# A change to a kernel

A Trainium2 kernel in raw Bass. Each change is traced through the code before it is run; then its result is given, and at the end why.

## The inputs

The reference program's inputs, by name, type and shape:

~~~text
L0_attn_x: float32 [2, 1024, 128]
L0_attn_ln_scale: float32 [128]
L0_attn_ln_bias: float32 [128]
L0_attn_wq: float32 [128, 128]
L0_attn_wk: float32 [128, 128]
L0_attn_wv: float32 [128, 128]
L0_ffn_gate_W: float32 [128, 8]
L0_ffn_W1: float32 [8, 128, 64]
L0_ffn_b1: float32 [8, 64]
L0_ffn_W2: float32 [8, 64, 128]
L0_ffn_b2: float32 [8, 128]
L0_ffn_Ws1: float32 [128, 64]
L0_ffn_bs1: float32 [64]
L0_ffn_Ws2: float32 [64, 128]
L0_ffn_bs2: float32 [128]
L0_ffn_route_scale: float32 []
L1_attn_Wq: float32 [128, 1024]
L1_attn_Wk: float32 [128, 512]
L1_attn_Wv: float32 [128, 512]
L1_attn_Wo: float32 [1024, 128]
L1_ffn_scale: float32 [128]
L1_ffn_gate_w: float32 [16, 128]
L1_ffn_gate_b: float32 [16]
L1_ffn_mlp1_w: float32 [16, 256, 128]
L1_ffn_mlp1_b: float32 [16, 256]
L1_ffn_mlp2_w: float32 [16, 128, 128]
L1_ffn_mlp2_b: float32 [16, 128]
~~~

## The kernel

This version passes the check below. Parts that the changes do not touch are left out, as marked.

~~~python
import math
from contextlib import ExitStack
import concourse.bass as bass
from concourse import mybir
F32 = mybir.dt.float32
BF16 = mybir.dt.bfloat16
F32R = mybir.dt.float32r
I32 = mybir.dt.int32
GUESS = float(0x5F3759DF)
ALU = mybir.AluOpType
ACT = mybir.ActivationFunctionType
AX_X = mybir.AxisListType.X
P = 128
B, S, D = 2, 1024, 128
T = B * S
NT = T // P
TB = S // P
CH = 512
NCH = T // CH
H0, HD0 = 16, 8
NPAIR = B * H0 // 2
NST = 6 * HD0
H1, KV1, D1 = 8, 4, 128
GQ = H1 // KV1
# ... lines 25 to 35 left out
    def __init__(self, engine, sem):
        self.engine, self.sem, self.n = engine, sem, 0
    def after(self, instruction):
        self.n += 1
        instruction.then_inc(self.sem, 1)
        self.engine.wait_ge(self.sem, self.n)
class Moments:
    def __init__(self, sb, name):
        self.raw = sb(f"{name}_raw", [P, NT, 6])
        self.both = sb(f"{name}_both", [P, NT, 2])
        self.of_root = sb(f"{name}_of_root", [P, NT])
        self.root = sb(f"{name}_root", [P, NT])
        self.inverse = sb(f"{name}_inverse", [P, NT])
        self.mean, self.variance = self.both[:, :, 0], self.both[:, :, 1]
def find_moments(dve, chain, src, moments):
    for tile in range(NT):
        last = dve.bn_stats(moments.raw[:, tile, :], src[:, tile, :])
    chain.after(last)
    for tile in range(NT):
        last = dve.bn_aggr(moments.both[:, tile, :], moments.raw[:, tile, :])
    chain.after(last)
def normalise(dve, chain, dst, src, moments, eps, root_asked, root_given, turn, ready=None):
    find_moments(dve, chain, src, moments)
    dve.tensor_scalar(moments.of_root[:, :], moments.variance, eps, None, ALU.add).then_inc(root_asked, 1)
    dve.wait_ge(root_given, turn + 1)
    chain.after(dve.reciprocal(moments.inverse[:, :], moments.root[:, :]))
    for tile in range(NT):
        last = dve.tensor_scalar(dst[:, tile, :], src[:, tile, :], moments.both[:, tile, 0:1], moments.inverse[:, tile:tile + 1],
                                 ALU.subtract, ALU.mult)
        if ready is not None and tile % 4 == 3:
            last.then_inc(ready, 1)
    if ready is None:
        chain.after(last)
def take_root(act, moments, root_asked, root_given, turn):
    act.wait_ge(root_asked, turn + 1)
    act.activation(moments.root[:, :], moments.of_root[:, :], ACT.Sqrt).then_inc(root_given, 1)
def transpose_tiles(pe, dst_bank, src, identity, chunk):
    for c in range(CH // P):
        last = pe.transpose(dst_bank[:, c * P:(c + 1) * P], src[:, chunk * (CH // P) + c, :], identity)
    return last
def inverse_root(dve, chain, out, value, work):
    chain.after(dve.tensor_scalar(work.bitcast(I32), value.bitcast(I32), 1, None, ALU.logical_shift_right))
    chain.after(dve.tensor_scalar(out.bitcast(I32), work.bitcast(I32), -1.0, GUESS, ALU.mult, ALU.add))
    chain.after(dve.tensor_scalar(value, value, -0.5, None, ALU.mult))
    for _ in range(3):
        chain.after(dve.tensor_tensor(work, out, out, ALU.mult))
        chain.after(dve.tensor_tensor(work, work, value, ALU.mult))
        chain.after(dve.scalar_tensor_tensor(out=out, in0=work, scalar=1.5, in1=out, op0=ALU.add, op1=ALU.mult))
QB = 4
class FirstMixture:
    def __init__(self, nc, ctx):
        def sb(name, shape, dt=F32):
            return ctx.enter_context(nc.sbuf_tensor(name, shape, dt))
        self.NP, self.NU, self.pad = E0 * F0 // P, E0 * F0 // P + 1, E0 + 8 - K0
        self.inT = sb("m0_inT", [P, T])
        self.moments = Moments(sb, "m0_token")
# ... lines 92 to 102 left out
        self.identity16 = sb("m0_identity16", [P, P], BF16)
# ... lines 104 to 132 left out
        of = slice(b * TB, (b + 1) * TB)
        return dve.tensor_scalar(self.moments.of_root[:, of], self.moments.variance[:, of], 1e-5, None, ALU.add)
    def find_inverse(self, dve, chain, b):
        of = slice(b * TB, (b + 1) * TB)
        inverse_root(dve, chain, self.moments.inverse[:, of], self.moments.of_root[:, of], self.moments.root[:, of])
    def normalise(self, dve, normed, x, c):
        for tile in range(4 * c, 4 * c + 4):
            last = dve.tensor_scalar(normed[:, tile, :], x[:, tile, :], self.moments.both[:, tile, 0:1],
                                     self.moments.inverse[:, tile:tile + 1], ALU.subtract, ALU.mult)
        return last
# ... lines 143 to 147 left out
    def score(self, act, gate_bank, b):
        of = slice(b * TB, (b + 1) * TB)
        return act.activation(self.weight[:, of, :], gate_bank[:, 0:TB * E0].rearrange("p (t e) -> p t e", e=E0), ACT.Exp, scale=-1.0)
    def rank(self, dve, chain, b):
        of, tiles = slice(b * TB, (b + 1) * TB), range(b * TB, (b + 1) * TB)
# ... lines 153 to 161 left out
        of, tiles = slice(b * TB, (b + 1) * TB), range(b * TB, (b + 1) * TB)
# ... lines 163 to 167 left out
    def weigh(self, dve, chain, b):
        of = slice(b * TB, (b + 1) * TB)
# ... lines 170 to 173 left out
        chain.after(dve.tensor_tensor(w, w, self.total[:, 1, of].unsqueeze(2).broadcast_to([P, TB, E0]), ALU.mult))
        chain.after(dve.tensor_copy(self.parts[:, of, 0, :], w))
# ... lines 176 to 190 stand in the diff
        self.w2 = t.rope[:, 2:4, :].rearrange("p a (e f) -> p (a e) f", f=D)
        self.raw, self.both = sb("m1_raw", [P, NT, 6]), sb("m1_both", [P, NT, 2])
        self.of_root, self.work, self.inverse = (sb(f"m1_{name}", [P, B, 2, TB]) for name in ("of_root", "work", "inverse"))
# ... lines 194 to 210 left out
        of, rows = slice(g * self.LOADED, (g + 1) * self.LOADED), slice(g * self.LOADED * P, (g + 1) * self.LOADED * P)
        return self.w1[:, of, :], d["L1_ffn_mlp1_w"][rows, :].rearrange("(e p) f -> p e f", p=P)
    def down_load(self, d, g):
        of, rows = slice(g * self.LOADED, (g + 1) * self.LOADED), slice(g * self.LOADED * P, (g + 1) * self.LOADED * P)
        return self.w2[:, of, :], d["L1_ffn_mlp2_w"][rows, :].rearrange("(e p) f -> p e f", p=P)
    def take_stats(self, dve, x, tiles):
        for tile in tiles:
            last = dve.bn_stats(self.raw[:, tile, :], x[:, tile, :])
        return last
    def aggregate(self, dve, chain, b):
        for tile in range(b * TB, (b + 1) * TB):
            last = dve.bn_aggr(self.both[:, tile, :], self.raw[:, tile, :])
        chain.after(last)
    def find_values(self, dve, chain, b):
        of = slice(b * TB, (b + 1) * TB)
        chain.after(dve.tensor_scalar(self.of_root[:, b, 0, :], self.both[:, of, 1], 1e-5, None, ALU.add))
        chain.after(dve.scalar_tensor_tensor(out=self.of_root[:, b, 1, :], in0=self.of_root[:, b, 0, :], scalar=1e-5,
                                             in1=self.both[:, of, 1], op0=ALU.mult, op1=ALU.add))
# ... lines 229 to 237 left out
        chain.after(dve.scalar_tensor_tensor(out=out, in0=work, scalar=1.5, in1=out, op0=ALU.add, op1=ALU.mult))
    def find_second_root(self, dve, chain, b):
        of = slice(b * TB, (b + 1) * TB)
# ... lines 241 to 243 left out
    def normalise(self, engine, x, tile):
        b, k = divmod(tile, TB)
        return engine.tensor_scalar(self.normed[:, tile, :], x[:, tile, :], self.both[:, tile, 0:1],
                                    self.inverse[:, b, 1, k:k + 1], ALU.subtract, ALU.mult)
    def add_input(self, engine, x, tile):
        return engine.scalar_tensor_tensor(out=x[:, tile, :], in0=self.normed[:, tile, :], scalar=self.second_root[:, tile:tile + 1],
                                           in1=x[:, tile, :], op0=ALU.mult, op1=ALU.add)
    def raise_in(self, act, bank, c):
        return act.activation(self.in_part[0][:, c * CH:(c + 1) * CH], bank, ACT.Copy, scale=self.scaleT[:, 0:1])
    def lower_in(self, dve, bank, c):
        cols = slice(c * CH, (c + 1) * CH)
        return dve.scalar_tensor_tensor(out=self.in_part[1][:, cols], in0=bank, scalar=self.scaleT[:, 0:1],
                                        in1=self.in_part[0][:, cols].bitcast(F32), op0=ALU.mult, op1=ALU.subtract)
    def gate(self, pe, bank, tile):
        cols, of = slice(tile * P, (tile + 1) * P), slice(tile % TB * E1, (tile % TB + 1) * E1)
# ... lines 259 to 262 left out
        of = slice(b * TB, (b + 1) * TB)
# ... lines 264 to 266 left out
        of = slice(b * TB, (b + 1) * TB)
# ... lines 268 to 277 left out
        of = slice(b * TB, (b + 1) * TB)
# ... lines 279 to 281 left out
        of = slice(b * TB, (b + 1) * TB)
        chain.after(dve.tensor_scalar(self.marked[:, of, 0:E1], self.marked[:, of, 0:E1], HIGH, None, ALU.is_equal))
    def exponentiate(self, act, b):
        of = slice(b * TB, (b + 1) * TB)
        return act.activation(self.powers[:, of, :], self.weight[:, of, :], ACT.Exp)
    def add_powers(self, dve, chain, b):
        of = slice(b * TB, (b + 1) * TB)
# ... lines 289 to 292 left out
        of = slice(b * TB, (b + 1) * TB)
# ... lines 294 to 329 left out
    ctx = ExitStack()
    with ctx:
        def sb(name, shape, dt=F32):
            return ctx.enter_context(nc.sbuf_tensor(name, shape, dt))
        def ps(name, shape):
            return ctx.enter_context(nc.psum_tensor(name, shape, F32))
        def sem(name):
            return ctx.enter_context(nc.semaphore(name))
        normed = t.normed0
        affine = sb("l0_affine", [P, 2, D])
        normedT = sb("l0_normedT", [P, T])
        moments = Moments(sb, "l0_token")
# ... lines 342 to 352 left out
        inverse = sb("inverse", [P, 2, TB])
# ... lines 354 to 363 left out
        w_in = sem("w_in")
        dve_step, root_asked, root_given = sem("dve_step"), sem("root_asked"), sem("root_given")
        normed_ready, tr_ready, tr_out = sem("normed_ready"), sem("tr_ready"), sem("tr_out")
# ... lines 367 to 375 left out
        filled, freed, joined, high_ready = sem("filled"), sem("freed"), sem("joined"), sem("high_ready")
        score_ready, prob_ready, used = sem("score_ready"), sem("prob_ready"), sem("used")
        heads_ready, inverse_ready = sem("heads_ready"), sem("inverse_ready")
# ... lines 379 to 547 left out
                def normalise_chunk(c):
                    for tile in range(4 * c, 4 * c + 4):
                        last = dve.tensor_scalar(normed[:, tile, :], t.x[:, tile, :], moments.both[:, tile, 0:1],
                                                 moments.inverse[:, tile:tile + 1], ALU.subtract, ALU.mult)
                    last.then_inc(normed_ready, 1)
# ... lines 553 to 844 left out
        last = dve.max(out=top[:, tile, :], in_=padded[:, tile, 0:experts])
# ... lines 846 to 848 left out
        last = dve.match_replace(out=marked[:, tile, :], in_to_replace=wanted[:, tile, :],
                                 in_values=padded[:, tile, :], imm_value=HIGH)
    chain.after(last)
    chain.after(dve.tensor_scalar(marked[:, :, 0:experts], marked[:, :, 0:experts], HIGH, None, ALU.is_equal))
def split_weights(dve, chain, weight, parts, rest):
# ... lines 854 to 856 left out
    return dve.tensor_tensor(parts[:, :, 2, :], rest[0], parts[:, :, 1, :], ALU.subtract)
def add_heads(dve, t, b, first, last):
    of = slice(first * HD0, last * HD0)
# ... lines 860 to 866 stand in the diff
        def sb(name, shape, dt=F32):
            return ctx.enter_context(nc.sbuf_tensor(name, shape, dt))
        def ps(name, shape, dt=F32):
            return ctx.enter_context(nc.psum_tensor(name, shape, dt))
        def sem(name):
            return ctx.enter_context(nc.semaphore(name))
# ... lines 873 to 877 left out
        hid_bank = [ps(f"m0_hid{i}", [P, CH]) for i in range(2)]
        wgt_bank = [ps(f"m0_wgt{i}", [P, CH]) for i in range(2)]
        sum_bank, turn_bank = ps("m0_sum", [P, CH]), ps("m0_turn", [P, NT // 4, D])
        spare = ps("m0_spare", [P, CH])
        part_bank = ps("m0_part", [3 * E0, CH], BF16)
        dve_step = sem("dve_step")
        normed_ready, tr_ready, tr_out = sem("normed_ready"), sem("tr_ready"), sem("tr_out")
        gate_ready, prob_ready = sem("gate_ready"), sem("prob_ready")
# ... lines 886 to 895 stand in the diff
                def take_parts(c):
                    cols = slice(c * CH, (c + 1) * CH)
                    dve.wait_ge(partT_ready, c + 1)
                    dve.tensor_copy(weightT[:, cols], part_bank[:, :]).then_inc(partT_out, 1)
                def add(c):
# ... lines 901 to 928 left out
                add(0)
                take_parts(3)
# ... lines 931 to 938 stand in the diff
                for c in range(NCH):
# ... lines 940 to 945 stand in the diff
                    m = ORDER[j]
                    act.wait_ge(hid_ready, c * NU + (j + 1))
                    if m < NP0:
                        wait_from(act, weighed_ready, c * NP0 + (m + 1 - NP0))
# ... lines 950 to 967 left out
                for c in range(1, NCH):
                    leave(c - 1)
                    if c == 1:
                        act.wait_ge(gate_ready, 2)
                        m0.score(act, spare, 1).then_inc(prob_ready, 1)
# ... lines 973 to 979 stand in the diff
                    m = ORDER[j]
                    wait_from(pe, act_ready, c * NU + (j - 1 if j else 0))
                    w = m0.w1[:, m, :, :].rearrange("p e f -> p (e f)") if m < NP0 else m0.ws1[:, :]
                    pe.matmul(hid_bank[j % 2][:, :], w, m0.inT[:, c * CH:(c + 1) * CH], start=True, stop=True).then_inc(hid_ready, 1)
# ... lines 984 to 1004 left out
                for c in range(NCH):
# ... lines 1006 to 1015 left out
                    for m in range(NP0):
# ... lines 1017 to 1036 left out
                            turn_parts(2)
                        if c == 1 and m == 3:
# ... lines 1039 to 1044 stand in the diff
NS = NB * QB
TURNS = [(k, j) for k in range(NB) for j in range(QB * (BLOCKS[k][2] + 1))]
NTURN = len(TURNS)
TURNED_BY = [sum(1 for k, _ in TURNS if k <= block) for block in range(NB)]
NPROJ = 2 + 2 * GQ + 2
NROT = NPROJ - 2
FIRST_ORDER = [0, 1, 3, 5, 6, 7, 2, 4]
FIRST_ROTATED = [u for u in FIRST_ORDER if u < NROT]
# ... lines 1053 to 1062 left out
def attention_order(last):
# ... lines 1064 to 1096 left out
    yield "output", NB - 1
    yield "close", NB - 1
def bank_before(last, step):
# ... lines 1100 to 1106 stand in the diff
        def sb(name, shape, dt=F32):
            return ctx.enter_context(nc.sbuf_tensor(name, shape, dt))
        def ps(name, shape):
# ... lines 1110 to 1120 stand in the diff
        v = sb("a1_v", [P, B, TB, D1])
        straight, swapped = sb("a1_straight", [P, 2, CH]), sb("a1_swapped", [P, 2, CH])
# ... lines 1123 to 1125 left out
        headsT = sb("a1_headsT", [P, 2, CH])
        lowest = sb("a1_lowest", [P, 2 * QB])
# ... lines 1128 to 1145 stand in the diff
        score_ready, lowest_ready, prob_ready = sem("score_ready"), sem("lowest_ready"), sem("prob_ready")
        turn_ready, used = sem("turn_ready"), sem("used")
        taken = [sem("taken_by_vector"), sem("taken_by_scalar")]
        heads_ready, out_ready, out_taken, added = sem("heads_ready"), sem("out_ready"), sem("out_taken"), sem("added")
        inverse_ready = sem("inverse_ready")
# ... lines 1151 to 1156 left out
        def from_one(n):
            return n + 1
        def place_of(b, u):
            return v[:, b, u % 2 * QB:(u % 2 + 1) * QB, :].rearrange("p t d -> p (t d)")
        def part_of(i, b, u):
            half = slice(u % 2 * CH, (u % 2 + 1) * CH)
            if u < 2:
                return kT[i][:, b, half]
            return qT[i][:, b, (u - 2) // 2, half]
# ... lines 1166 to 1169 left out
        def project(pe, bank, b, u):
            if u < NROT:
                which = GQ if u < 2 else (u - 2) // 2
                first = b * S + u % 2 * CH
                cols = slice(first, first + CH)
# ... lines 1175 to 1177 left out
            else:
                for c in range(QB):
                    first = b * S + (u % 2 * QB + c) * P
                    last = pe.matmul(bank[:, c * P:(c + 1) * P], inT_whole[:, first:first + P], w_whole[:, GQ + 1, :], start=True, stop=True)
                last.then_inc(v_ready, 1)
        def table_of(u, of):
# ... lines 1184 to 1203 stand in the diff
            last.then_inc(swapped_ready, 1)
        def score(pe, n):
# ... lines 1206 to 1209 left out
            for first in range(0, width, CH):
                cols = min(CH, width - first)
                dst, rows = scores[n % 2][:, first:first + cols], slice(tile * P, (tile + 1) * P)
# ... lines 1213 to 1232 left out
                body(g, g == KV1 - 1)
        with nc.Block() as block:
# ... lines 1235 to 1247 stand in the diff
                for g in range(KV1 - 1):
                    sp.wait_ge(v_ready, from_one(g * 4 + 4))
                    load(g + 1)
                    sp.wait_ge(out_ready, from_one(g * NB + NB))
                    load_out(g + 1)
                sp.wait_ge(rotated, from_one(rotations(LAST, 1, NROT - 1)))
                for g in range(m1.GROUPS):
                    sp.dma_start(*m1.up_load(d, g)).then_inc(mix_up_in[g], 16)
                for g in range(m1.GROUPS):
                    sp.dma_start(*m1.down_load(d, g)).then_inc(mix_down_in, 16)
                sp.wait_ge(mix_down_in, 16 * m1.GROUPS)
            @block.gpsimd
            def _(pool):
                pool.sem_inc(rotated, 1)
                pool.sem_inc(crossed_ready, 1 + DIRECT)
# ... lines 1263 to 1275 stand in the diff
                    pool.wait_ge(high_ready, from_one(count))
                    pool.tensor_tensor(part_of(1, b, u), turned_pair[:, slot, :], part_of(0, b, u).bitcast(F32), ALU.subtract).then_inc(rotated, 1)
                def add_rotation(b, u, slot, count):
                    pool.wait_ge(swapped_ready, from_one(count))
                    if not isinstance(count, int) or count > 1:
                        pool.wait_ge(rotated, from_one(count - 1))
                    pool.tensor_tensor(crossed[:, :], swapped[:, slot, :], table_of(u, 1), ALU.mult).then_inc(crossed_ready, 1)
# ... lines 1283 to 1296 stand in the diff
                    pool.wait_ge(mix_small_in, 16 * 5)
                    pool.tensor_copy(m1.gate_part[0][:, :], m1.gate_w[:, :]).then_inc(mix_gate_split, 1)
                    pool.wait_ge(mix_gate_split, 1)
                    pool.tensor_tensor(m1.gate_part[1][:, :], m1.gate_w[:, :], m1.gate_part[0][:, :].bitcast(F32),
                                       ALU.subtract).then_inc(mix_gate_split, 1)
# ... lines 1302 to 1310 left out
                def body(g, last):
                    for what, n in attention_order(last):
# ... lines 1313 to 1326 left out
                        if what == "close":
                            b, _, half = BLOCKS[n]
                            xs = t.x[:, b * TB + half * QB:b * TB + half * QB + QB, :]
                            pool.wait_ge(out_taken, from_one(g * NB + (n + 1)))
                            pool.wait_ge(added, from_one(g * NB + n))
                            pool.tensor_tensor(xs, xs, part[:, n % 2, :, :], ALU.add).then_inc(added, 1)
                each_head(pool, body)
            @block.vector
            def _(dve):
# ... lines 1336 to 1355 stand in the diff
                        chain.after(m1.take_stats(dve, t.x, range(QB * i, QB * (i + 1))))
                    if step == "moments":
# ... lines 1358 to 1394 left out
                def body(g, last):
                    for what, n in attention_order(last):
# ... lines 1397 to 1408 left out
                        if what == "close":
                            dve.wait_ge(prob_ready, from_one(g * NS + (QB * n + QB)))
                            dve.reciprocal(inverse[:, n % 4, :], weight[:, n % 4, :]).then_inc(inverse_ready, 1)
                            dve.wait_ge(inverse_ready, from_one(g * NB + (n + 1)))
                            dve.wait_ge(out_ready, from_one(g * NB + (n + 1)))
                            dve.wait_ge(added, from_one(g * NB + max(n - 1, 0)))
                            dve.tensor_tensor(part[:, n % 2, :, :], proj_bank[:, :].rearrange("p (t d) -> p t d", d=D),
                                              inverse[:, n % 4, :].unsqueeze(2).broadcast_to([P, QB, D]), ALU.mult).then_inc(out_taken, 1)
                each_head(dve, body)
            @block.scalar
# ... lines 1419 to 1439 stand in the diff
                            act.wait_ge(mix_turned, n[1] + 1)
                            m1.raise_in(act, proj_bank[:, :], n[1]).then_inc(mix_high, 1)
# ... lines 1442 to 1459 left out
                        if what == "take":
                            act.wait_ge(used, from_one(g * NTURN + TURNED_BY[n]))
                            act.wait_ge(out_ready, from_one(g * NB + max(n - 1, 0)))
                            act.activation(headsT[:, n % 2, :], sum_bank[:, :], ACT.Copy).then_inc(heads_ready, 1)
                each_head(act, body)
            @block.tensor
# ... lines 1466 to 1492 stand in the diff
                            if n[1] == 0:
                                pe.wait_ge(mix_small_in, 16 * 5)
                                pe.wait_ge(out_taken, from_one(g * NB + (bank_before(last, (what, n))[1] + 1)))
# ... lines 1496 to 1521 left out
                        if what == "score":
# ... lines 1523 to 1527 left out
                            pe.wait_ge(prob_ready, from_one(g * NS + (n - 1)))
                            score(pe, n)
                        if what == "turn":
                            k, j = n
# ... lines 1532 to 1537 stand in the diff
                            last_turn.then_inc(turn_ready, 1)
                        if what == "use":
# ... lines 1540 to 1557 left out
def layer1_mixture(nc, t, m1, out):
# ... lines 1559 to 1562 left out
    HID, DOWN, GATED = 3, 3, 4
    FIRST = NCH // B
    ctx = ExitStack()
    with ctx:
        def sb(name, shape, dt=F32):
            return ctx.enter_context(nc.sbuf_tensor(name, shape, dt))
        def ps(name, shape, dt=F32):
            return ctx.enter_context(nc.psum_tensor(name, shape, dt))
        def sem(name):
            return ctx.enter_context(nc.semaphore(name))
# ... lines 1573 to 1575 left out
        hid_bank = [ps(f"m1_hid{i}", [P, CH]) for i in range(HID)]
        down_bank = [ps(f"m1_down{i}", [P, QT, D]) for i in range(DOWN)]
        turn_bank = ps("m1_turn", [P, CH])
        gate_bank = ps("m1_gate", [P, TB * E1])
        dve_step, root_found = sem("dve_step"), sem("root_found")
        normed_ready, tr_ready, tr_high, tr_low = sem("normed_ready"), sem("tr_ready"), sem("tr_high"), sem("tr_low")
# ... lines 1582 to 1585 left out
        down_ready, summed, scaled_ready, added = sem("down_ready"), sem("summed"), sem("scaled_ready"), sem("added")
# ... lines 1587 to 1601 left out
            def _(sp):
                for c in range(NCH):
                    sp.wait_ge(summed, (c + 1) * UNITS * OWN)
                    sp.wait_ge(added, (c + 1) * UNITS)
                    b, first = c // FIRST, c % FIRST * CH
                    sp.dma_start(out[b, first:first + CH, :].rearrange("(t p) d -> p t d", p=P),
                                 t.x[:, QT * c:QT * (c + 1), :]).then_inc(stored, 16)
                sp.wait_ge(stored, 16 * NCH)
# ... lines 1610 to 1693 left out
                def raise_in(c):
                    act.wait_ge(tr_ready, c - FIRST + 1)
                    m1.raise_in(act, turn_bank[:, :], c).then_inc(tr_high, 1)
# ... lines 1697 to 1790 left out
def two_layers(nc, d, out):
    t = Tensors()
    ctx = ExitStack()
    with ctx:
        def sb(name, shape, dt=F32):
            return ctx.enter_context(nc.sbuf_tensor(name, shape, dt))
        t.x = sb("x", [P, NT, D])
        t.identity = sb("identity", [P, P])
# ... lines 1799 to 1815 stand in the diff
    half = (np.arange(0, D1, 2, dtype=f32) / f32(D1)).astype(f32)
    inverse_frequency = (f32(1.0) / np.power(f32(10000.0), half)).astype(f32)
# ... lines 1818 to 1854 left out
~~~

## The check

Each version is built for the chip and then run in the instruction-level simulator with its race detector on. The run must end, and the outputs must be finite and agree with the reference within bounds. A version can fail by a data race, a semaphore race, a deadlock, NaN or inf, wrong values, a read of memory that it has not written, or a refusal by the build. The simulator fills memory that was never written with NaN and refuses most reads of bytes that still belong to an earlier tile. The race detector takes semaphore waits and drains, with what follows from them, as order. Queue order serves between TensorE's matmuls and transposes, except in the row-tile case below; on another engine it does not order a compute instruction's write after an earlier compute instruction's read, whatever the distance. It also counts as data races, when nothing orders them, two engines on one PSUM bank and 32-partition quadrant, reads included; two matmuls from different row tiles of one tiling mode into one bank and quadrant; and two Pool instructions in which different Q7 cores both read or both write the same 16 partitions, the cores being counted from each operand's start partition. A wait on an engine's compute instruction covers its earlier compute instructions. Most reads of SBUF or PSUM bytes last written under another tensor's name are refused, padding included.

## Change 1, to the kernel above

~~~diff
--- before.py
+++ after.py
@@ -176,15 +176,56 @@
         chain.after(dve.tensor_tensor(rest, w, self.parts[:, of, 0, :], ALU.subtract))
         chain.after(dve.tensor_copy(self.parts[:, of, 1, :], rest))
         return dve.tensor_tensor(self.parts[:, of, 2, :], rest, self.parts[:, of, 1, :], ALU.subtract)
+class SecondAttention:
+    def __init__(self, nc, ctx, t):
+        def sb(name, shape, dt=F32):
+            return ctx.enter_context(nc.sbuf_tensor(name, shape, dt))
+        self.normed = t.normed0
+        self.inT = [sb(f"a1_inT{i}", [P, T], F32R) for i in range(2)]
+        self.inT_whole = sb("a1_inT_whole", [P, T])
+        self.w_whole = sb("a1_w_whole", [P, GQ + 2, D1])
+        self.w_in2 = [sb(f"a1_w_part{i}", [P, GQ + 1, D1], F32R) for i in range(2)]
+        self.mask16, self.identity16 = sb("a1_mask16", [P, P], BF16), sb("a1_identity16", [P, P], BF16)
+        self.moments = Moments(sb, "a1_token")
+    def loads(self, d, g):
+        yield self.w_whole[:, 0:GQ, :].rearrange("p q d -> p (q d)"), d["L1_attn_Wq"][:, bass.ds(g * (GQ * D1), GQ * D1)]
+        yield self.w_whole[:, GQ, :], d["L1_attn_Wk"][:, bass.ds(g * D1, D1)]
+        yield self.w_whole[:, GQ + 1, :], d["L1_attn_Wv"][:, bass.ds(g * D1, D1)]
+    def raise_weights(self, pool):
+        return pool.tensor_copy(self.w_in2[0][:, :, :], self.w_whole[:, 0:GQ + 1, :])
+    def lower_weights(self, pool):
+        return pool.tensor_tensor(self.w_in2[1][:, :, :], self.w_whole[:, 0:GQ + 1, :], self.w_in2[0][:, :, :].bitcast(F32), ALU.subtract)
+    def take_stats(self, dve, chain, x, b):
+        for tile in range(b * TB, (b + 1) * TB):
+            last = dve.bn_stats(self.moments.raw[:, tile, :], x[:, tile, :])
+        chain.after(last)
+    def aggregate(self, dve, chain, b):
+        of = slice(b * TB, (b + 1) * TB)
+        for tile in range(b * TB, (b + 1) * TB):
+            last = dve.bn_aggr(self.moments.both[:, tile, :], self.moments.raw[:, tile, :])
+        chain.after(last)
+        chain.after(dve.tensor_scalar(self.moments.of_root[:, of], self.moments.variance[:, of], 1e-5, None, ALU.add))
+    def find_inverse(self, dve, chain, b):
+        of = slice(b * TB, (b + 1) * TB)
+        inverse_root(dve, chain, self.moments.inverse[:, of], self.moments.of_root[:, of], self.moments.root[:, of])
+    def normalise(self, engine, x, tile):
+        return engine.tensor_scalar(self.normed[:, tile, :], x[:, tile, :], self.moments.both[:, tile, 0:1],
+                                    self.moments.inverse[:, tile:tile + 1], ALU.subtract, ALU.mult)
+    def raise_in(self, act, bank, c):
+        return act.activation(self.inT[0][:, c * CH:(c + 1) * CH], bank, ACT.Copy)
+    def lower_in(self, dve, bank, c):
+        cols = slice(c * CH, (c + 1) * CH)
+        return dve.tensor_tensor(self.inT[1][:, cols], bank, self.inT[0][:, cols].bitcast(F32), ALU.subtract)
+    def keep_whole(self, act, bank, c):
+        return act.activation(self.inT_whole[:, c * CH:(c + 1) * CH], bank, ACT.Copy)
 class SecondMixture:
     PAD = E1 + 8 - K1
     LOADED = 4
     GROUPS = E1 // LOADED
-    def __init__(self, nc, ctx, t):
+    def __init__(self, nc, ctx, t, a1):
         def sb(name, shape, dt=F32):
             return ctx.enter_context(nc.sbuf_tensor(name, shape, dt))
-        self.normed = sb("m1_normed", [P, NT, D])
-        self.in_part = [sb(f"m1_inT{i}", [P, T], F32R) for i in range(2)]
+        self.normed, self.in_part = a1.normed, a1.inT
         self.queries = [sb(f"m1_room{i}", [P, B, GQ, S], F32R) for i in range(2)]
         self.w1_part = [room[:, 0, :, :].rearrange("p q (e f) -> p (q e) f", f=F1) for room in self.queries]
         self.w1 = t.rope[:, 0:2, :].rearrange("p a (e f) -> p (a e) f", f=F1)
@@ -860,7 +901,7 @@
     half = t.x[:, b * TB:(b + 1) * TB, of].rearrange("p t (h w) -> p h t w", w=HD0)
     src = t.attn0[:, b * S:(b + 1) * S].rearrange("p (h t w) -> p h t w", h=H0, w=HD0)[:, first:last, :, :]
     return dve.tensor_tensor(half, half, src, ALU.add)
-def layer0_mixture(nc, t, m0):
+def layer0_mixture(nc, t, d, m0, a1):
     NP0, NU = m0.NP, m0.NU
     ctx = ExitStack()
     with ctx:
@@ -886,10 +927,16 @@
         parts_ready, partT_ready, partT_out = sem("parts_ready"), sem("partT_ready"), sem("partT_out")
         hid_ready, act_ready, wgt_ready, weighed_ready = sem("hid_ready"), sem("act_ready"), sem("wgt_ready"), sem("weighed_ready")
         shared_used, part32_ready = sem("shared_used"), sem("part32_ready")
+        next_w_in, next_w_high, next_root = sem("next_w_in"), sem("next_w_high"), sem("next_root")
+        next_normed, next_turned, next_high, next_low = sem("next_normed"), sem("next_turned"), sem("next_high"), sem("next_low")
         sum_ready, out_ready, turn_ready, added = sem("sum_ready"), sem("out_ready"), sem("turn_ready"), sem("added")
         FIRST = NCH // B
         ORDER = [NP0] + list(range(NP0))
         with nc.Block() as block:
+            @block.sync
+            def _(sp):
+                for dst, src in a1.loads(d, 0):
+                    sp.dma_start(dst, src).then_inc(next_w_in, 16)
             @block.vector
             def _(dve):
                 chain = Chain(dve, dve_step)
@@ -931,8 +978,19 @@
                 for c in range(2, NCH):
                     for m in range(NP0):
                         weigh_hidden(c, m)
-                        if m == NP0 - 1:
+                        if m == 1:
                             add(c - 1)
+                        if c == 2 and m == 1:
+                            dve.wait_ge(added, 2)
+                            a1.take_stats(dve, chain, t.x, 0)
+                        if c == 2 and m == 2:
+                            a1.aggregate(dve, chain, 0)
+                        if c == 2 and m == 3:
+                            a1.find_inverse(dve, chain, 0)
+                            dve.sem_inc(next_root, 1)
+                for c in range(FIRST):
+                    dve.wait_ge(next_high, c + 1)
+                    a1.lower_in(dve, hid_bank[c][:, :], c).then_inc(next_low, 1)
                 add(NCH - 1)
             @block.gpsimd
             def _(pool):
@@ -940,6 +998,16 @@
                     cols = slice(c * CH, (c + 1) * CH)
                     pool.wait_ge(partT_out, c + 1)
                     pool.tensor_copy(weightT32[:, cols], weightT[:, cols]).then_inc(part32_ready, 1)
+                    if c == 1:
+                        pool.tensor_copy(a1.mask16[:, :], t.mask32[:, :])
+                        pool.tensor_copy(a1.identity16[:, :], t.identity[:, :])
+                        pool.wait_ge(next_w_in, 48)
+                        a1.raise_weights(pool).then_inc(next_w_high, 1)
+                        pool.wait_ge(next_w_high, 1)
+                        a1.lower_weights(pool)
+                pool.wait_ge(next_root, 1)
+                for tile in range(TB):
+                    a1.normalise(pool, t.x, tile).then_inc(next_normed, 1)
             @block.scalar
             def _(act):
                 def activate(c, j):
@@ -973,7 +1041,13 @@
                     if c + 1 < NCH:
                         for j in range(NU):
                             activate(c + 1, j)
+                for c in range(FIRST):
+                    act.wait_ge(next_turned, c + 1)
+                    a1.raise_in(act, hid_bank[c][:, :], c).then_inc(next_high, 1)
                 leave(NCH - 1)
+                for c in range(FIRST):
+                    act.wait_ge(next_low, c + 1)
+                    a1.keep_whole(act, hid_bank[c][:, :], c)
             @block.tensor
             def _(pe):
                 def up(c, j):
@@ -1039,6 +1113,10 @@
                             turn_parts(3)
                         if m == 0 and c:
                             turn_sum(c - 1)
+                for c in range(FIRST):
+                    pe.wait_ge(next_normed, (c + 1) * 4)
+                    pe.wait_ge(act_ready, NCH * NU)
+                    transpose_tiles(pe, hid_bank[c], a1.normed, t.identity[:, :], c).then_inc(next_turned, 1)
                 turn_sum(NCH - 1)
 BLOCKS = [(b, q, half) for b in range(B) for half in reversed(range(TB // QB)) for q in range(GQ)]
 NB = len(BLOCKS)
@@ -1100,7 +1178,7 @@
     users = [e for e in attention_order(last) if e[0] in ("project", "output") or e[0] == "mix" and e[1][0] in ("turn", "gate")]
     i = users.index(step)
     return users[i - 1] if i else None
-def layer1_attention(nc, t, d, m1):
+def layer1_attention(nc, t, d, a1, m1):
     SLOTS = 4
     ctx = ExitStack()
     with ctx:
@@ -1110,11 +1188,8 @@
             return ctx.enter_context(nc.psum_tensor(name, shape, F32))
         def sem(name):
             return ctx.enter_context(nc.semaphore(name))
-        normed, inT, qT = m1.normed, m1.in_part, m1.queries
-        moments = Moments(sb, "a1_token")
-        inT_whole = sb("a1_inT_whole", [P, T])
-        w_whole = sb("a1_w_whole", [P, GQ + 2, D1])
-        w_in2 = [sb(f"a1_w_part{i}", [P, GQ + 1, D1], F32R) for i in range(2)]
+        normed, inT, qT = a1.normed, a1.inT, m1.queries
+        inT_whole, w_whole, w_in2, mask16, identity16 = a1.inT_whole, a1.w_whole, a1.w_in2, a1.mask16, a1.identity16
         w_o = sb("a1_wo", [P, GQ, D])
         kT = [sb(f"a1_kT{i}", [P, B, S], F32R) for i in range(2)]
         turned_pair = sb("a1_rotated", [P, 2, CH])
@@ -1128,18 +1203,18 @@
         weight = sb("a1_weight", [P, 4, QB])
         inverse = sb("a1_inverse", [P, 4, QB])
         part = sb("a1_part", [P, 2, QB, D])
-        mask16, identity16 = sb("a1_mask16", [P, P], BF16), sb("a1_identity16", [P, P], BF16)
         scores = [ps(f"a1_scores{i}", [P, S]) for i in range(2)]
         turn_bank = [ps(f"a1_turn{i}", [P, CH]) for i in range(2)]
         sum_bank, proj_bank = ps("a1_sum", [P, CH]), ps("a1_proj", [P, CH])
         first_banks = [proj_bank] + turn_bank + [sum_bank]
-        DIRECT = 4
-        dve_step, root_asked, root_given = sem("dve_step"), sem("root_asked"), sem("root_given")
+        DIRECT, FIRST = 4, NCH // B
+        turned_bank = [proj_bank[:, :], turn_bank[1][:, :]]
+        dve_step = sem("dve_step")
         normed_ready, tr_ready, tr_out = sem("normed_ready"), sem("tr_ready"), sem("tr_out")
         tr_whole = sem("tr_whole")
         tr_low, w_high, w_split = sem("tr_low"), sem("w_high"), sem("w_split")
         summed_ready, high_ready = sem("rotation_summed"), sem("rotation_high")
-        w_in, wo_in, cast_ready = sem("w_in"), sem("wo_in"), sem("cast_ready")
+        w_in, wo_in = sem("w_in"), sem("wo_in")
         rot_ready, straight_ready, swapped_ready = sem("rot_ready"), sem("straight_ready"), sem("swapped_ready")
         crossed_ready, rotated = sem("crossed_ready"), sem("rotated")
         v_ready, v_taken = sem("v_ready"), sem("v_taken")
@@ -1184,20 +1259,20 @@
             return t.rope[:, (2 if u < 2 else 0) + of, u % 2 * CH:(u % 2 + 1) * CH]
         def straighten(dve, bank, u, slot, count):
             dve.wait_ge(rot_ready, from_one(count))
-            if not isinstance(count, int) or count > 2:
-                dve.wait_ge(rotated, from_one(count - 2))
+            if count > 2:
+                dve.wait_ge(summed_ready, from_one(count - 2))
             dve.tensor_tensor(straight[:, slot, :], bank[:, :], table_of(u, 0), ALU.mult).then_inc(straight_ready, 1)
         def swap(act, bank, slot, count):
             act.wait_ge(straight_ready, from_one(count))
-            if not isinstance(count, int) or count > 2:
-                act.wait_ge(rotated, from_one(count - 2))
+            if count > 2:
+                act.wait_ge(summed_ready, from_one(count - 2))
             for half in range(2):
                 to, of = slice(half * 64, half * 64 + 64), slice(64 - half * 64, 128 - half * 64)
                 last = act.activation(swapped[to, slot, :], bank[of, :], ACT.Copy)
             last.then_inc(swapped_ready, 1)
         def cross(dve, bank, u, slot, count):
             if count > 2:
-                dve.wait_ge(rotated, from_one(count - 2))
+                dve.wait_ge(summed_ready, from_one(count - 2))
             for half in range(2):
                 to, of = slice(half * 64, half * 64 + 64), slice(64 - half * 64, 128 - half * 64)
                 last = dve.tensor_tensor(swapped[to, slot, :], bank[of, :], table_of(u, 1)[to, :], ALU.mult)
@@ -1235,13 +1310,11 @@
             @block.sync
             def _(sp):
                 def load(g):
-                    sp.dma_start(w_whole[:, 0:GQ, :].rearrange("p q d -> p (q d)"), d["L1_attn_Wq"][:, bass.ds(g * (GQ * D1), GQ * D1)]).then_inc(w_in, 16)
-                    sp.dma_start(w_whole[:, GQ, :], d["L1_attn_Wk"][:, bass.ds(g * D1, D1)]).then_inc(w_in, 16)
-                    sp.dma_start(w_whole[:, GQ + 1, :], d["L1_attn_Wv"][:, bass.ds(g * D1, D1)]).then_inc(w_in, 16)
+                    for dst, src in a1.loads(d, g):
+                        sp.dma_start(dst, src).then_inc(w_in, 16)
                 def load_out(g):
                     for q in range(GQ):
                         sp.dma_start(w_o[:, q, :], d["L1_attn_Wo"][bass.ds(g * (GQ * D1) + q * D1, D1), :]).then_inc(wo_in, 16)
-                load(0)
                 load_out(0)
                 for dst, src in m1.small_loads(d):
                     sp.dma_start(dst, src).then_inc(mix_small_in, 16)
@@ -1263,13 +1336,14 @@
                 pool.sem_inc(added, 1)
                 pool.sem_inc(summed_ready, 1)
                 pool.sem_inc(high_ready, 1)
-                pool.tensor_copy(mask16[:, :], t.mask32[:, :]).then_inc(cast_ready, 1)
-                pool.tensor_copy(identity16[:, :], t.identity[:, :]).then_inc(cast_ready, 1)
+                pool.sem_inc(w_in, 48)
+                pool.sem_inc(w_high, 1)
+                pool.sem_inc(w_split, 1)
                 def split_weights_of(count):
                     pool.wait_ge(w_in, count * 48)
-                    pool.tensor_copy(w_in2[0][:, :, :], w_whole[:, 0:GQ + 1, :]).then_inc(w_high, 1)
+                    a1.raise_weights(pool).then_inc(w_high, 1)
                     pool.wait_ge(w_high, count)
-                    pool.tensor_tensor(w_in2[1][:, :, :], w_whole[:, 0:GQ + 1, :], w_in2[0][:, :, :].bitcast(F32), ALU.subtract).then_inc(w_split, 1)
+                    a1.lower_weights(pool).then_inc(w_split, 1)
                 def split_rotation(b, u, slot, count):
                     pool.wait_ge(summed_ready, from_one(count))
                     pool.tensor_copy(part_of(0, b, u), turned_pair[:, slot, :]).then_inc(high_ready, 1)
@@ -1283,14 +1357,25 @@
                     pool.wait_ge(crossed_ready, from_one(count))
                     pool.tensor_tensor(turned_pair[:, slot, :], straight[:, slot, :], crossed[:, :], ALU.add).then_inc(summed_ready, 1)
                     split_rotation(b, u, slot, count)
-                split_weights_of(1)
-                for i, u in enumerate(FIRST_ROTATED):
-                    if i < DIRECT:
-                        pool.wait_ge(swapped_ready, from_one(i + 1))
-                        pool.tensor_tensor(turned_pair[:, i % 2, :], straight[:, i % 2, :], swapped[:, i % 2, :], ALU.add).then_inc(summed_ready, 1)
-                        split_rotation(0, u, i % 2, i + 1)
-                    else:
-                        add_rotation(0, u, i % 2, i + 1)
+                def sum_first(i):
+                    pool.wait_ge(swapped_ready, from_one(i + 1))
+                    if i >= 2:
+                        pool.wait_ge(rotated, from_one(i - 1))
+                    pool.tensor_tensor(turned_pair[:, i % 2, :], straight[:, i % 2, :], swapped[:, i % 2, :], ALU.add).then_inc(summed_ready, 1)
+                def lower_first(i):
+                    u = FIRST_ROTATED[i]
+                    pool.wait_ge(high_ready, from_one(i + 1))
+                    pool.tensor_tensor(part_of(1, 0, u), turned_pair[:, i % 2, :], part_of(0, 0, u).bitcast(F32), ALU.subtract).then_inc(rotated, 1)
+                sum_first(0)
+                sum_first(1)
+                lower_first(0)
+                sum_first(2)
+                lower_first(1)
+                lower_first(2)
+                sum_first(3)
+                lower_first(3)
+                for i in range(DIRECT, NROT):
+                    add_rotation(0, FIRST_ROTATED[i], i % 2, i + 1)
                 def split_gate():
                     pool.memset(m1.padded[:, :, E1:m1.PAD], LOW).then_inc(mix_low_set, 1)
                     pool.memset(m1.wanted[:, :, K1:8], LOW).then_inc(mix_low_set, 1)
@@ -1336,20 +1421,37 @@
                 chain = Chain(dve, dve_step)
                 for s in (straight_ready, lowest_ready, taken[0], out_taken, inverse_ready):
                     dve.sem_inc(s, 1)
-                normalise(dve, chain, normed, t.x, moments, 1e-5, root_asked, root_given, 0, normed_ready)
-                for c in range(NCH):
-                    cols = slice(c * CH, (c + 1) * CH)
-                    dve.wait_ge(tr_out, c + 1)
-                    dve.tensor_tensor(inT[1][:, cols], scores[c // 2][:, c % 2 * CH:(c % 2 + 1) * CH], inT[0][:, cols].bitcast(F32),
-                                      ALU.subtract).then_inc(tr_low, 1)
-                for i, u in enumerate(FIRST_ROTATED):
+                def lower_in(c):
+                    dve.wait_ge(tr_out, c - FIRST + 1)
+                    a1.lower_in(dve, turned_bank[c - FIRST], c).then_inc(tr_low, 1)
+                def rotate(i):
+                    u = FIRST_ROTATED[i]
                     bank = first_banks[FIRST_ORDER.index(u) % 4]
                     straighten(dve, bank, u, i % 2, i + 1)
                     if i < DIRECT:
                         cross(dve, bank, u, i % 2, i + 1)
-                for n in range(QB):
+                def take_lowest(n):
                     dve.wait_ge(score_ready, from_one(n + 1))
                     find_lowest(dve, n)
+                def normalise_chunk(c):
+                    for tile in range(QB * c, QB * (c + 1)):
+                        last = a1.normalise(dve, t.x, tile)
+                    last.then_inc(normed_ready, 1)
+                for i in range(DIRECT):
+                    rotate(i)
+                a1.take_stats(dve, chain, t.x, 1)
+                a1.aggregate(dve, chain, 1)
+                take_lowest(0)
+                take_lowest(1)
+                a1.find_inverse(dve, chain, 1)
+                rotate(DIRECT)
+                take_lowest(2)
+                normalise_chunk(FIRST)
+                rotate(DIRECT + 1)
+                take_lowest(3)
+                normalise_chunk(FIRST + 1)
+                lower_in(FIRST)
+                lower_in(FIRST + 1)
                 def mix(step, i):
                     if step == "stats":
                         dve.wait_ge(added, from_one(LAST * NB + NB // B))
@@ -1419,21 +1521,35 @@
             def _(act):
                 for s in (swapped_ready, v_taken, prob_ready, taken[1], heads_ready):
                     act.sem_inc(s, 1)
-                take_root(act, moments, root_asked, root_given, 0)
-                for c in range(NCH):
-                    act.wait_ge(tr_ready, c + 1)
-                    act.activation(inT[0][:, c * CH:(c + 1) * CH], scores[c // 2][:, c % 2 * CH:(c % 2 + 1) * CH], ACT.Copy).then_inc(tr_out, 1)
-                for c in range(NCH):
-                    act.wait_ge(tr_low, c + 1)
-                    act.activation(inT_whole[:, c * CH:(c + 1) * CH], scores[c // 2][:, c % 2 * CH:(c % 2 + 1) * CH], ACT.Copy).then_inc(tr_whole, 1)
-                for i in range(2):
+                def raise_rotation(i):
+                    act.wait_ge(summed_ready, from_one(i + 1))
+                    act.activation(part_of(0, 0, FIRST_ROTATED[i]), turned_pair[:, i % 2, :], ACT.Copy).then_inc(high_ready, 1)
+                def take_value(i):
                     act.wait_ge(v_ready, from_one(i + 1))
                     act.activation(place_of(0, NROT + i), first_banks[FIRST_ORDER.index(NROT + i) % 4][:, :], ACT.Copy).then_inc(v_taken, 1)
-                for i in range(DIRECT, NROT):
+                def swap_first(i):
                     swap(act, first_banks[FIRST_ORDER.index(FIRST_ROTATED[i]) % 4], i % 2, i + 1)
-                for n in range(QB):
+                def exponentiate_first(n):
                     act.wait_ge(lowest_ready, from_one(n + 1))
                     exponentiate(act, n)
+                raise_rotation(0)
+                raise_rotation(1)
+                take_value(0)
+                take_value(1)
+                raise_rotation(2)
+                raise_rotation(3)
+                exponentiate_first(0)
+                exponentiate_first(1)
+                swap_first(DIRECT)
+                exponentiate_first(2)
+                swap_first(DIRECT + 1)
+                exponentiate_first(3)
+                for c in range(FIRST, NCH):
+                    act.wait_ge(tr_ready, c - FIRST + 1)
+                    a1.raise_in(act, turned_bank[c - FIRST], c).then_inc(tr_out, 1)
+                for c in range(FIRST, NCH):
+                    act.wait_ge(tr_low, c - FIRST + 1)
+                    a1.keep_whole(act, turned_bank[c - FIRST], c).then_inc(tr_whole, 1)
                 def body(g, last):
                     for what, n in attention_order(last):
                         if what == "mix" and n[0] == "turn":
@@ -1466,27 +1582,26 @@
             def _(pe):
                 for s in (rot_ready, v_ready, score_ready, turn_ready, used, out_ready):
                     pe.sem_inc(s, 1)
-                for c in range(NCH):
-                    pe.wait_ge(normed_ready, c + 1)
-                    transpose_tiles(pe, scores[c // 2][:, c % 2 * CH:(c % 2 + 1) * CH], normed, t.identity[:, :], c).then_inc(tr_ready, 1)
-                pe.wait_ge(w_split, 1)
-                pe.wait_ge(cast_ready, 2)
-                for i, u in enumerate(FIRST_ORDER):
-                    if i < 2:
-                        pe.wait_ge(tr_low, i + 1)
-                    if u >= NROT:
-                        pe.wait_ge(tr_whole, u - NROT + 1)
+                def project_first(i):
+                    u = FIRST_ORDER[i]
                     if i >= 4:
                         pe.wait_ge(swapped_ready, from_one(i - 3))
                     project(pe, first_banks[i % 4], 0, u)
+                for i in range(6):
+                    project_first(i)
                 pe.wait_ge(rotated, from_one(3))
-                pe.wait_ge(tr_whole, NCH)
-                for n in range(QB):
-                    if n >= 2:
-                        pe.wait_ge(prob_ready, from_one(n - 1))
+                score(pe, 0)
+                project_first(6)
+                score(pe, 1)
+                project_first(7)
+                for n in range(2, QB):
+                    pe.wait_ge(prob_ready, from_one(n - 1))
                     score(pe, n)
                 pe.wait_ge(v_taken, from_one(2))
                 pe.wait_ge(swapped_ready, from_one(NROT))
+                for c in range(FIRST, NCH):
+                    pe.wait_ge(normed_ready, c - FIRST + 1)
+                    transpose_tiles(pe, turned_bank[c - FIRST], normed, t.identity[:, :], c).then_inc(tr_ready, 1)
                 def body(g, last):
                     for what, n in attention_order(last):
                         if what == "mix" and n[0] == "turn":
@@ -1532,6 +1647,8 @@
                             m = TURNS.index(n)
                             if j == 0:
                                 pe.wait_ge(prob_ready, from_one(g * NS + QB * (k + 1)))
+                            if g == 0 and m == 1:
+                                pe.wait_ge(tr_whole, NCH - FIRST)
                             pe.wait_ge(taken[m % 2], from_one(g * (NTURN // 2) + m // 2))
                             for c in range(skipped(k, j) // P, QB):
                                 last_turn = pe.transpose(turn_bank[m % 2][:, c * P:(c + 1) * P], probs[:, k % 2, c, j * P:(j + 1) * P], t.identity[:, :])
@@ -1799,17 +1916,17 @@
         t.mask32 = sb("mask32", [P, P])
         t.rope = sb("rope", [P, 4, S])
         t.parts_dram = [nc.dram_tensor(f"{name}_parts", (3, B * P, S), BF16, kind="Internal").ap() for name in ("q", "k")]
+        t.normed0 = sb("normed0", [P, NT, D])
+        a1 = SecondAttention(nc, ctx, t)
         with ExitStack() as first_layer:
-          t.values0 = first_layer.enter_context(nc.sbuf_tensor("values0", [P, B * H0 * TB * HD0], F32))
-          t.attn0 = first_layer.enter_context(nc.sbuf_tensor("attn0", [P, B * H0 * TB * HD0], F32))
-          t.normed0 = first_layer.enter_context(nc.sbuf_tensor("normed0", [P, NT, D], F32))
-          m0 = FirstMixture(nc, first_layer)
-          layer0(nc, t, d, m0)
-          layer0_mixture(nc, t, m0)
-        with ExitStack() as second_layer:
-          m1 = SecondMixture(nc, second_layer, t)
-          layer1_attention(nc, t, d, m1)
-          layer1_mixture(nc, t, m1, out)
+            t.values0 = first_layer.enter_context(nc.sbuf_tensor("values0", [P, B * H0 * TB * HD0], F32))
+            t.attn0 = first_layer.enter_context(nc.sbuf_tensor("attn0", [P, B * H0 * TB * HD0], F32))
+            m0 = FirstMixture(nc, first_layer)
+            layer0(nc, t, d, m0)
+            layer0_mixture(nc, t, d, m0, a1)
+        m1 = SecondMixture(nc, ctx, t, a1)
+        layer1_attention(nc, t, d, a1, m1)
+        layer1_mixture(nc, t, m1, out)
 def shape_constants():
     import numpy as np
     f32 = np.float32
~~~

### Trace

1. Hunks in order.
   - `SecondAttention` is new. It owns `a1_inT0/1`, `a1_inT_whole`, the weights, the masks and `Moments`.
   - `SecondMixture` takes `normed` and `in_part` from it.
   - `layer0_mixture` gets seven `next_*` semaphores and an SP load. On DVE `add(c-1)` moves to m==1, with stats, root and lowering of batch 0. Pool casts and normalises, ACT raises and keeps, and PE transposes into `hid_bank[0..1]`.
   - `layer1_attention` drops those steps for batch 0. `straighten`, `swap` and `cross` wait on `summed_ready`. Pool pre-increments `w_in`, `w_high` and `w_split`. The first rotations are reordered, ACT writes their high parts, and batch 1 is transposed through `proj_bank` and `turn_bank[1]`.
   - A turn wait for m==1 is added, and the contexts are rearranged.

2. Space. Growth while layer 0 is live: inT 16 KiB, whole 8 KiB, weights 2 + 3 KiB, casts 0.5 KiB, moments under 1 KiB, about 30 KiB. Layer 0's remaining allocations are left out, so no total can be formed. In layer 1, `layer1_attention` only exchanges `m1_normed` for `normed0`, both 8 KiB. PSUM gains no tensor.

3. Does the earlier `add(1)` deadlock? At c=2, m=1 DVE has weighed (2,0) and (2,1). PE calls `turn_sum(1)` at m==0. ACT's `leave(1)` comes before its `activate(3, j)`. An activation for m of chunk 3 needs `weighed_ready` 2*NP0+m+1, so m=0 needs only weigh (2,0). Nothing printed needs a later DVE step.

4. Stats of batch 0. `dve.wait_ge(added, 2)` follows `add(1)`, so tiles 0 to 7 are final. `aggregate` ends in `chain.after`, and so does `find_inverse`. `dve.sem_inc(next_root, 1)` is a sequencer step, but the chain wait before it has already seen completion. Pool therefore reads finished `both` and `inverse`. Later adds touch tiles 8 to 15.

5. Pool in layer 0. `wait_ge(next_w_in, 48)` needs all three DMAs in full. `lower_weights` follows `wait_ge(next_w_high, 1)`. Both are SBUF only, legal for Pool. The final `lower_weights` has no increment; its reader is in the next Block. The diff relies on the Block boundary for this and for `keep_whole`. The Trainium skill does not say how that boundary works.

6. Hidden banks. PE waits `next_normed` 4, then 8, and `act_ready` NCH*NU, so every activation's read of both banks is over. For c=0: `next_turned` 1, ACT raise, `next_high` 1, DVE lower, `next_low` 1, ACT keep. Can ACT and DVE meet on one bank? ACT raises bank 1 while DVE lowers bank 0; keep(0) waits for lower(0). The PSUM page of the Trainium skill forbids two engines on one bank and quadrant, reads included; each pair here has a wait. ACT raises before `leave(3)`, PE transposes before `turn_sum(3)`, DVE lowers before `add(3)`: the same order on all three, so no cycle.

7. First projections. FIRST_ORDER is 0,1,3,5,6,7,2,4 and all read batch 0, written in the earlier Block under the same tensor names. i=4 rewrites bank 0 after `swapped_ready` 2 (cross 0); i=5 after 3; i=6 rewrites `turn_bank[1]` after 4; i=7 rewrites `sum_bank` after 5.

8. Rotation slots. For `straighten` count 3, slot 0, the reader is sum 1, and the wait is `summed_ready` 2, which pre-increment plus sum 1 gives. Count 5 waits 4. In `add_rotation` the sum waits `crossed_ready`, so `summed_ready` also covers the read of `swapped`. Pre-increment 1+DIRECT=5 and count 5 waits 6, as needed.

9. `turned_pair`. `sum_first(2)` waits `rotated` 2, after lower 0, which waited `high_ready` 2 and so ACT's read. `sum_first(3)` waits 3 with lower 1 done. `add_rotation` count 5 waits `rotated` 5, after lower 3. Mixed incrementers on `high_ready`? ACT brings it to 5; Pool passes that wait in `lower_first(3)` before its own increment. The order is fixed.

10. Cycle among engines? PE does projections 0 to 5, waits `rotated` 4, then scores 0. Lower 2 needs ACT raise 2, behind values 0 and 1, which are projections 4 and 5, already issued. DVE `rotate(4)` needs projection 6, issued before score 1. `take_lowest(2)` needs score 2, hence exponentiation 0, which ACT does before `swap_first(4)`. `exponentiate_first(2)` follows the swap, whose straighten precedes `take_lowest(2)`. `rotate(5)` needs projection 7. This closes.

11. Batch 1. Tiles 8 to 15 get stats, root and normalisation on DVE with chain waits. PE waits `v_taken` 3 and `swapped_ready` 7 before `proj_bank` and `turn_bank[1]`: value 0 left the former and swap of i=6 the latter. ACT and DVE alternate by `tr_ready`, `tr_out` and `tr_low`.

12. The removed `pe.wait_ge(tr_whole, NCH)` once covered later use of the `scores` banks and of batch 1. Now only turn m=1 waits for 2. Turn m=0 uses `turn_bank[0]`, free after `v_taken`. Could a body project or output touch `proj_bank` before turn m=1? `bank_before` returns None for the first user. The order of steps is in left-out lines, so this stays open as the weakest point.

13. `w_in` pre-incremented by 48. The DMA page of the Trainium skill advises that a DMA semaphore be 0 at first DMA use. Here load(1) is issued after `v_ready` 5, long after Pool's increment, and Pool waits 96, the full total of 48+48. The count is exact and cannot be met by a partial set. Whether a check objects is not shown.

14. Static counts. `body(g, g == KV1 - 1)` makes g a Python integer as printed, so `count > 2` and `g == 0` are decided at build.

15. Weighing. No printed line yields a certain fault. The riskiest new access is the batch 1 transposition through `proj_bank`; its earlier readers are closed by `v_taken` 3 and its later writer by the `tr_whole` wait, if the left-out order puts turn m=1 first. Space in layer 0 is second. The forecast is that the version passes.

Verdict before the run: it passes the check (chance of passing: 72 in 100).

### Result

The version failed with a semaphore race.

~~~text
SemaphoreRace: PE (I-9033) waits for semaphore $187 swapped_ready >= 2, which can be met by Activation (I-8013) (incremented it to 1), DVE (I-6962) (incremented it to 2) and also by DVE (I-6962) (incremented it to 2), DVE (I-6966) (incremented it to 3): on hardware the wait may pass after either.
~~~

## Trying a fix

PE's wait in `project_first(4)` is `swapped_ready` at least 2. It is meant to count Activation's `act.sem_inc(s, 1)` (I-8013) and DVE's `cross` of rotation 0 (I-6962). DVE's `cross` of rotation 1 (I-6966) needs only the projection before that wait, so it is not ordered after the wait. Nor does anything order Activation's opening increment before it: the two DVE increments alone can make 2. The change removed `tr_low` and `tr_whole` from PE's path, whose chain through Activation had supplied that order. The repair must put the opening increment ahead of every cross. DVE makes the first four real increments, so queue order on DVE supplies this without a new wait. Of the other printed opening increments, `high_ready` alone meets another engine first, and Pool both makes that increment and waits on it.

~~~diff
--- before.py
+++ after.py
@@ -1420,5 +1420,5 @@
             def _(dve):
                 chain = Chain(dve, dve_step)
-                for s in (straight_ready, lowest_ready, taken[0], out_taken, inverse_ready):
+                for s in (straight_ready, swapped_ready, lowest_ready, taken[0], out_taken, inverse_ready):
                     dve.sem_inc(s, 1)
                 def lower_in(c):
@@ -1520,5 +1520,5 @@
             @block.scalar
             def _(act):
-                for s in (swapped_ready, v_taken, prob_ready, taken[1], heads_ready):
+                for s in (v_taken, prob_ready, taken[1], heads_ready):
                     act.sem_inc(s, 1)
                 def raise_rotation(i):
~~~

DVE now raises `swapped_ready` to 1 before its crosses bring it to 5, in one order. Activation's swaps follow `straight_ready` 6, hence after cross 3, and bring it to 7, so every printed count keeps its value. No space or wait is added. The remaining risk is a second fault hidden behind this one, above all a use of `proj_bank` or batch 1 in the left-out order before the `tr_whole` wait. Chance of passing: 77 in 100.

The patched version passed the check.

The run confirms that moving the opening increment of `swapped_ready` to DVE cures the race with no added wait; the patched version was not run on a chip. It gives up neither an overlap nor a part of the change. One sentence of the cause is false: "`high_ready` alone meets another engine first". `w_in` does too: `pool.sem_inc(w_in, 48)` precedes the 16s of SP's loads. Both opening increments stayed on Pool in the passing run. "The repair must put the opening increment ahead of every cross" is too strict: for PE's wait for 2 it is enough that the opening increment comes before cross 1, the first one which that wait does not count.

## Why change 1 failed

The rule comes from the message: a wait must not be satisfiable by different sets of increments. An increment that the wait does not count is safe when it is ordered after the wait, or after all the increments that the wait counts, an opening unit on another engine among them. Cross 1 was ordered after cross 0, but neither after ACT's unit nor after PE's wait.

In the kernel before the change, DVE first waited on `root_given` and on `tr_out`, both raised by ACT after its `sem_inc`. The change removed the first and left waits on `tr_out` only after the rotations.

By the code's arithmetic a chip would likely be unharmed: a late unit makes the wait ask for one more cross, never one fewer, and ACT's unit comes unconditionally. Not run.

The trace in hindsight. Step 7 stopped too soon: "i=4 rewrites bank 0 after `swapped_ready` 2 (cross 0)". The bank is indeed rewritten after cross 0, with either set of increments, but the step took ACT's unit to be in the count already and never asked who adds it. Step 9 put the right question, "Mixed incrementers on `high_ready`?", but only to that semaphore, and without naming Pool's initial unit, so its argument was incomplete though its conclusion holds. Step 1 listed the dropped steps, and step 12 looked at one removed wait, PE's on `tr_whole`, yet no step listed the waits of DVE on ACT that went with them. Step 15's "No printed line yields a certain fault" was therefore false, and so was its forecast of a pass.

Steps 12 and 13 left doubts about `proj_bank` and the 48 on `w_in`; the patched version keeps both unchanged and passes.

To carry over. When a change removes start-up waits between two engines, take each semaphore whose initial `sem_inc` is on one engine and whose first real increment is on another, and check that every increment which a wait does not count still comes after that wait or after all that it counts, the initial unit included. A remaining chain of waits can supply this order, and so can queue order once the unit is moved to the engine of the first real increment.
